# A change to a kernel

A Trainium2 kernel in raw Bass. Each change is traced through the code before it is run; then its result is given, and at the end why.

## The inputs

From the reference program:

~~~python
kernel_name = 'mk_hybrid_d1_jaxref_r4_d95e26'
~~~

The reference program's inputs, by name, type and shape:

~~~text
L0_attn_a_x: float32 [4, 1024, 256]
L0_attn_a_W1: float32 [256, 768]
L0_attn_a_b1: float32 [768]
L0_attn_a_Wp: float32 [256, 256]
L0_attn_a_bp: float32 [256]
L0_attn_b_Wq: float32 [256, 256]
L0_attn_b_Wk: float32 [256, 256]
L0_attn_b_Wv: float32 [256, 256]
L0_attn_b_Wo: float32 [256, 256]
L0_attn_b_last_k_init: float32 [63, 16, 16]
L0_attn_b_last_v_init: float32 [63, 16, 16]
L0_ffn_w_gate: int32 [768, 256]
L0_ffn_w_up: int32 [768, 256]
L0_ffn_w_down: int32 [256, 768]
~~~

## The kernel

This version passes the check below. Parts that the changes do not touch are left out, as marked.

~~~python
from contextlib import ExitStack
import numpy as np
import concourse.bass as bass
from concourse import mybir
P = 128
B, S, E = 4, 1024, 256
HEADS, DH = 16, 16
GROUPS, HG = 4, 4
W = 64
HIDDEN = 768
NT = S // P
HALF = S // 2
KPAD = W + S + W
# ... lines 14 to 17 left out
M_HID = HIDDEN // P
# ... lines 19 to 22 left out
RING = 3
V_FIRST = 3
ALU = mybir.AluOpType
ACT = mybir.ActivationFunctionType
AX = mybir.AxisListType
# ... lines 28 to 30 left out
I32 = mybir.dt.int32
class Plan:
    def __init__(self, causal):
        self.causal = causal
        self.vt = NT if causal else NT + 1
        self.n_j = NT if causal else NT + 1
        self.last = (3, 7) if causal else (4, 8)
        self.opens = (0, 0) if causal else (0, 4)
        self.a_units = [u for i in range(NT) for u in self.units(i, P * (i + 1) if causal else P + W)]
# ... lines 40 to 44 left out
        self.ring = [e for e in self.events if e[0] in "QATB"]
        kinds = ["MD" if e[0] in "MD" else e[0] for e in self.events]
        self.nth = {e: kinds[:n].count(kinds[n]) for n, e in enumerate(self.events)}
        self.slot = {e: (n + 2) % RING for n, e in enumerate(self.ring)}
        self.before = {e: self.ring[n - RING] if n >= RING else None for n, e in enumerate(self.ring)}
# ... lines 50 to 52 left out
    def a_width(self, i):
        return P * (i + 1) if self.causal else P + W
    def queries(self, j):
        if self.causal:
# ... lines 57 to 60 left out
    def order(self, lead):
        events = []
        pe = dve = act = 0.0
        free = [0.0] * RING
# ... lines 65 to 71 left out
        def early(kind, p, n):
            nonlocal pe, dve, act
            events.append((kind, p, n))
            if kind == "Q":
                pe = max(pe, free[-RING]) + 2.7
                act = max(act, pe) + 1.8
                dve = max(dve, act - 0.9) + 1.8
                free.append(act)
                stacked[p, n] = max(dve + 2.0, max(stacked.values(), default=0.0) - 2.0) + 8.5
            else:
                pe += 0.9
                act = max(act, pe) + 0.3
                dve = max(dve, act) + 0.35
        def flush(now, force=lambda e: False):
            nonlocal pe, dve, act
            while later:
# ... lines 88 to 94 left out
                if kind == "T":
                    pe = max(pe, at, free[-RING]) + 0.3
# ... lines 97 to 99 left out
                elif kind == "V":
                    pe = max(pe, at) + 0.0017 * self.b_width(k)
                    if k in self.last:
                        later.append((pe + 0.2, ("C" if g < GROUPS - 1 else "D", g, self.last.index(k))))
                elif kind == "C":
                    act = max(act, at) + 0.5
                    later.append((act + 2.8, ("R", g, k)))
                elif kind == "R":
                    dve = max(dve, at) + 0.15
                    later.append((dve + 2.8, ("M", g, k)))
                elif kind == "M":
                    dve = max(dve, at) + 1.2
                    later.append((dve + 0.1, ("H", g, k)))
                elif kind == "D":
                    dve = max(dve, at) + 4.6
                    later.append((dve + 0.1, ("H", g, k)))
                elif kind == "H":
                    act = max(act, at) + 0.5
                    later.append((act + 1.5, ("K", g, k)))
                elif kind == "K" and (g, k) == (GROUPS - 1, 0):
                    for t in range(4):
                        later.append((at + 3.0 + 0.9 * t, ("O", 0, t)))
# ... lines 122 to 131 stand in the diff
            gb, kb = divmod(b_next, self.n_b)
            start = max(pe, free[-RING])
            a_at = float("inf")
            if ga < GROUPS and (ga < 2 or (ga - 2) in rows_at):
                need = (ga // 2, 1 if self.a_units[ka][0] >= 4 else 0)
                a_at = max(start, stacked.get(need, float("inf")))
            can_b = gb < GROUPS and gb in rows_at and rows_at[gb] <= max(start, act)
            if fill and not can_b and a_at > pe + 0.3:
                early(*fill.pop(0))
                continue
# ... lines 142 to 147 left out
            if can_a and (not can_b or a_work < b_work + lead):
                i, _, heads, _ = self.a_units[ka]
                w = heads * self.a_width(i)
                pe = max(pe, free[-RING], a_at) + 0.05 + 0.12 * heads + 0.00042 * w
# ... lines 152 to 158 left out
            else:
                while b_next == 0 and fill:
                    early(*fill.pop(0))
# ... lines 162 to 166 left out
                pe = max(pe, free[-RING], rows_at[gb]) + 0.05 + 0.08 * heads + 0.00042 * w
# ... lines 168 to 172 left out
                if kb + 1 in self.b_upto:
                    later.append((act + (1.2 if self.causal else 0.1), ("V", gb, j)))
        flush(float("inf"))
        return max(pe, dve, act), events
PLANS = (Plan(True), Plan(False))
A_BASE = (0, GROUPS * PLANS[0].n_a)
B_BASE = (0, GROUPS * PLANS[0].n_b)
V_BASE = (0, GROUPS * PLANS[0].n_j)
A_ALL = A_BASE[1] + GROUPS * PLANS[1].n_a
B_ALL = B_BASE[1] + GROUPS * PLANS[1].n_b
V_ALL = V_BASE[1] + GROUPS * PLANS[1].n_j
# ... lines 184 to 191 stand in the diff
    img_gu = nc.dram_tensor("img_gu", [P, 6144], F32, kind="Internal").ap()
    ones_dram = nc.dram_tensor("ones_dram", [2, HEADS * KPAD], BF16, kind="Internal").ap()
    with ExitStack() as ctx:
        where = [16512]
        def region(size):
            at = where[0]
            where[0] += (size + 31) // 32 * 32
            assert where[0] <= nc.sbuf_usable_end, where[0]
            return at
        def at(name, address, shape, dt):
            return nc.alloc_sbuf_tensor_at(name, shape, dt, offset=address)
        def sb(name, shape, dt):
            n = int(np.prod(shape[1:])) * (2 if dt == BF16 else 4)
            return at(name, region(n), shape, dt)
        def sem(name):
            return ctx.enter_context(nc.semaphore(name))
        ring = ctx.enter_context(nc.psum_tensor("ring", [P, RING, 2, 512], F32))
        opsum = ctx.enter_context(nc.psum_tensor("opsum", [P, 2, 512], F32))
        X = sb("X", [P, NT, E], F32)
        r_xt = region(18432 + 12288)
        xt_hi = at("xt_hi", r_xt, [P, 2, KPAD], F32R)
        xt_lo = at("xt_lo", r_xt + 2 * KPAD * 4, [P, 2, KPAD], F32R)
# ... lines 214 to 224 left out
        raw_i = [at(f"raw_i{i}", r_z + 36864 * i, [P, 3072], I32) for i in range(2)]
        st_hi = [at(f"st_hi{i}", r_z + 36864 * i + 12288, [P, 3072], F32R) for i in range(2)]
        st_lo = [at(f"st_lo{i}", r_z + 36864 * i + 24576, [P, 3072], F32R) for i in range(2)]
# ... lines 228 to 231 left out
        gate = at("gate", r_p, [P, 2, HALF], F32)
        hid = at("hid", r_p + 4096, [P, 2, HALF], F32)
        xn = at("xn", r_p + 28672, [P, 4, E], F32)
        V = sb("V", [P, NT + 1, HEADS, DH, 2], F32)
# ... lines 236 to 239 left out
        w_dn_sb = sb("w_dn_sb", [P, M_HID, 512], F32R)
# ... lines 241 to 243 left out
        x_next = at("x_next", r_o, [P, NT, E], F32)
        ident = sb("ident", [P, P], F32)
        ident_b = sb("ident_b", [P, P], BF16)
        mask_a = [sb("mask_a0", [P, P], BF16), sb("mask_a1", [P, P + W], BF16)]
        mask_b = sb("mask_b", [P, P + W], BF16)
        peak = sb("peak", [P, 2, 32], F32)
        peak_b = sb("peak_b", [32, 2, P], BF16)
        bias_p = sb("bias_p", [P, E], F32)
        bias_qk = sb("bias_qk", [P, 4], F32)
        bias_q4 = sb("bias_q4", [P, 4], F32)
        v_pre = sb("v_pre", [W, E], F32)
        k_pre = sb("k_pre", [P, 2, 3, W], BF16)
        stats = sb("stats", [P, NT, 6], F32)
        mv = sb("mv", [P, NT, 2], F32)
        std = sb("std", [P, NT], F32)
        rstd = sb("rstd", [P, NT], F32)
# ... lines 260 to 265 stand in the diff
        ones_b = at("ones_b", r_p + 8192, [P, 2, 144], BF16)
        bv_col = at("bv_col", r_p + 9216, [P, 2], F32)
        bv_all = at("bv_all", r_p + 9344, [P, 2, P], F32)
        s_small = sem("small_loaded")
        s_raw = [sem("raw_loaded0"), sem("raw_loaded1")]
        s_split = sem("weights_split")
# ... lines 272 to 277 stand in the diff
        go_on = {n: sem(f"go_on_{n}") for n in ("pool", "dve", "act", "pe")}
        out_stored = sem("out_stored")
        x_free = sem("x_free")
        names = {}
        for n in ("x_in qkv_in wp_in gu_in ones_in kpads stats_done aggr_done std_done rstd_done xn_done "
                  "turned xhi_done xlo_done qk_ready qk_evac part_hi part_rest part_mid part_lo stack0 stack1 stack2 "
                  "v_ready v_half v_done masked direct a_ready a_max t_ready peak_hi peak_done peak_rows "
                  "b_ready exp_done pv_done o_copied sums_out0 sums_out1 rsum_done rsum_back0 rsum_back1 "
                  "bcast_done on_f on_hi_done on_lo_done packed0 packed1 x_bias proj_ready res_half res_done "
                  "gu_ready gate_done hid_done h_hi_done h_lo_done table_in").split():
            names[n] = sem(n)
        (x_in, qkv_in, wp_in, gu_in, ones_in, kpads, stats_done, aggr_done, std_done, rstd_done, xn_done,
         turned, xhi_done, xlo_done, qk_ready, qk_evac, part_hi, part_rest, part_mid, part_lo, stack0, stack1, stack2,
         v_ready, v_half, v_done, masked, direct, a_ready, a_max, t_ready, peak_hi, peak_done, peak_rows,
         b_ready, exp_done, pv_done, o_copied, sums_out0, sums_out1, rsum_done, rsum_back0, rsum_back1,
         bcast_done, on_f, on_hi_done, on_lo_done, packed0, packed1, x_bias, proj_ready, res_half, res_done,
         gu_ready, gate_done, hid_done, h_hi_done, h_lo_done, table_in) = names.values()
# ... lines 295 to 298 left out
        totals = {
            x_in: 16, qkv_in: 32, wp_in: 32, gu_in: 64, ones_in: 32, kpads: 2,
            stats_done: 4 * NT, aggr_done: 4 * NT, std_done: 8, rstd_done: 8, xn_done: 4 * NT,
            turned: 8, xhi_done: 8, xlo_done: 8,
# ... lines 303 to 309 left out
            proj_ready: 4 * NT, res_half: 4 * NT, res_done: 4 * NT,
            gu_ready: 24, gate_done: 24, hid_done: 24, h_hi_done: 24, h_lo_done: 24, table_in: 8,
        }
        assert set(totals) == set(names.values())
        first = {x_in: 16, qkv_in: 16, stats_done: NT, aggr_done: NT, std_done: 2, rstd_done: 2, xn_done: NT,
                 turned: 2, xhi_done: 2, xlo_done: 2}
        counted = range(min(s.num for s in totals), max(s.num for s in totals) + 1)
        assert len(counted) == len(totals)
        weights = [(att_a, 2 * 768, False), (att_b, 2 * 768, False), (w_dn, M_HID * 256, True),
# ... lines 319 to 324 left out
        def flat(slot):
            return ring[:, slot, :, :].rearrange("p a c -> p (a c)")
        def heads_of(slot, unit, width):
            return flat(slot).rearrange("p (h c) -> p h c", c=unit[3])[:, 0:unit[2], 0:width]
        def part_of(n):
# ... lines 330 to 332 left out
            return k_part[:, heads, :, cols(h)]
        def proj_bank(t):
            return (ring[:, 2, 0, :], ring[:, 2, 1, :], opsum[:, 0, :])[t % 3]
        def normed(g):
            return osb if g == GROUPS - 1 else onf
        def cols(h):
            return slice(W + HALF * h, W + HALF * h + HALF)
        @block.gpsimd
        def _(pool):
            pool.memset(ident[:], 0.0).then_inc(s_pool, 1)
            pool.memset(mask_f[:], MASKED).then_inc(s_pool, 1)
            pool.wait_ge(s_pool, 1)
            pool.affine_select(out=ident[:], in_=ident[:], compare_op=ALU.not_equal, fill=1.0, base=0,
                               pattern=[[-1, P]], channel_multiplier=1).then_inc(s_pool, 1)
            pool.wait_ge(s_pool, 3)
            pool.affine_select(out=mask_f[:, 0, 0:P], in_=mask_f[:, 0, 0:P], compare_op=ALU.is_gt, fill=0.0,
                               base=0, pattern=[[1, P]], channel_multiplier=-1).then_inc(s_pool, 1)
            for n, lo in ((1, 1), (2, 0)):
                m = mask_f[:, n, :]
                pool.affine_select(out=m, in_=m, compare_op=ALU.is_gt, fill=0.0, base=lo,
                                   pattern=[[-1, P + W]], channel_multiplier=1).then_inc(s_pool, 1)
            pool.wait_ge(s_pool, 6)
            for n, lo in ((1, 1), (2, 0)):
                m = mask_f[:, n, :]
                pool.affine_select(out=m, in_=m, compare_op=ALU.is_ge, fill=MASKED, base=lo + W - 1,
                                   pattern=[[-1, P + W]], channel_multiplier=1).then_inc(s_pool, 1)
            pool.memset(ones_b[:], 1.0).then_inc(s_pool, 1)
            pool.memset(table[:], 0.0).then_inc(s_pool, 1)
            for t in (xt_hi, xt_lo):
                for c in (0, W + S):
                    pool.memset(t[:, :, c:c + W].bitcast(F32), 0.0).then_inc(s_pool, 1)
            pool.memset(V[:], 1.0).then_inc(s_pool, 1)
# ... lines 365 to 370 left out
            with pool.Fori(0, B):
                for a in range(2):
# ... lines 373 to 377 left out
                    if a == 0:
                        pool.wait_ge(x_free, 1)
                        pool.tensor_tensor(X[:], x_next[:], bias_p[:, None, :].to_broadcast([P, NT, E]),
# ... lines 381 to 385 left out
                    for e in plan.events:
# ... lines 387 to 392 left out
                        elif a == 0 and kind == "B" and k + 1 in plan.b_upto:
# ... lines 394 to 401 left out
                    for k in range(12):
# ... lines 403 to 405 left out
                        pool.tensor_tensor(h_lo[:, m, c], hid[:, k % 2, :], h_hi[:, m, c].bitcast(F32),
# ... lines 407 to 409 left out
        def _(dve):
            for n, (_, width, ints) in enumerate(weights):
# ... lines 412 to 415 left out
                if ints:
                    dve.tensor_copy(raw[i][:, 0:width], raw_i[i][:, 0:width]).then_inc(s_split, 1)
                    dve.wait_ge(s_split, 3 * n + 1)
                else:
                    dve.engine_nop().then_inc(s_split, 1)
                if n == 2:
                    src = raw[i][:, 0:width].rearrange("p (m c) -> p m c", m=M_HID)
                    hi, lo = w_dn_sb[:, :, 0:256], w_dn_sb[:, :, 256:512]
                else:
                    src, hi, lo = raw[i][:, 0:width], st_hi[i][:, 0:width], st_lo[i][:, 0:width]
                dve.tensor_copy(hi, src).then_inc(s_split, 1)
                dve.wait_ge(s_split, 3 * n + 2)
                dve.tensor_tensor(lo, src, hi.bitcast(F32), ALU.subtract).then_inc(s_split, 1)
# ... lines 429 to 434 stand in the diff
            dve.tensor_copy(mask_a[1][:], mask_f[:, 1, :]).then_inc(s_split, 1)
            dve.tensor_copy(mask_b[:], mask_f[:, 2, :]).then_inc(s_split, 1)
            for m in range(4):
                dve.tensor_scalar(bias_q4[:, m:m + 1], bias_qk[:, m:m + 1], (QSCALE, 1.0)[m % 2], None,
                                  ALU.mult).then_inc(s_split, 1)
            done = 3 * len(weights) + 8
            dve.tensor_copy(k_pre[:, :, 0, :], k_raw[:]).then_inc(s_split, 1)
            for n in range(2):
                dve.wait_ge(s_split, done + 1)
                src = k_raw[:] if n == 0 else k_res[:, :, 0, :]
                dve.tensor_tensor(k_res[:, :, n, :], src, k_pre[:, :, n, :], ALU.subtract).then_inc(s_split, 1)
                dve.wait_ge(s_split, done + 2)
                dve.tensor_copy(k_pre[:, :, n + 1, :], k_res[:, :, n, :]).then_inc(s_split, 1)
                done += 2
            dve.wait_ge(s_split, done + 1)
            dve.wait_ge(s_bias, 2)
            dve.tensor_tensor(bias_p[:], bias_p[:], ring[:, 0, 0, 0:E], ALU.add).then_inc(s_bias, 1)
# ... lines 452 to 456 left out
            def stats_of(n, t):
                src = x_next if n == 3 else X
                if n < 3:
                    dve.wait_ge(res_done, NT * n + t + 1)
                dve.bn_stats(stats[:, t, :], src[:, t, :]).then_inc(stats_done, 1)
                dve.wait_ge(stats_done, NT * (n % 4) + t + 1)
                dve.bn_aggr(mv[:, t, :], stats[:, t, :]).then_inc(aggr_done, 1)
            def scale(n, h, base):
                src = x_next if n == 3 else X
                dve.wait_ge(std_done, 2 * base + h + 1)
                dve.reciprocal(rstd[:, 4 * h:4 * h + 4], std[:, 4 * h:4 * h + 4]).then_inc(rstd_done, 1)
                dve.wait_ge(rstd_done, 2 * base + h + 1)
                if 2 * base + h:
                    dve.wait_ge(turned, 2 * base + h)
                for t in range(4 * h, 4 * h + 4):
                    dve.tensor_scalar(xn[:, t % 4, :], src[:, t, :], mv[:, t, 0:1], rstd[:, t:t + 1],
                                      ALU.subtract, ALU.mult).then_inc(xn_done, 1)
            def second_part(h, base):
                dve.wait_ge(xhi_done, 2 * base + h + 1)
                dve.tensor_tensor(xt_lo[:, :, cols(h)], ring[:, h, :, :], xt_hi[:, :, cols(h)].bitcast(F32),
                                  ALU.subtract).then_inc(xlo_done, 1)
            def residual(n, t, psum):
                dve.wait_ge(proj_ready, NT * n + t + 1)
                dve.tensor_tensor(X[:, t, :], X[:, t, :], psum[:, 0:E], ALU.add).then_inc(res_half, 1)
                dve.wait_ge(res_half, NT * n + t + 1)
                dve.tensor_tensor(X[:, t, :], X[:, t, :], psum[:, E:2 * E], ALU.add).then_inc(res_done, 1)
# ... lines 483 to 497 left out
            def attention(a):
                plan = PLANS[a]
                for e in plan.events:
# ... lines 501 to 503 left out
                    elif kind == "Q":
# ... lines 505 to 508 left out
                    elif kind == "A":
                        i, h, heads, _ = unit = plan.a_units[k]
                        dve.wait_ge(a_ready, A_BASE[a] + g * plan.n_a + k + 1)
                        dve.tensor_reduce(peak[:, g % 2, :].rearrange("p (h i) -> p h i", i=NT)[:, h:h + heads, i],
                                          heads_of(plan.slot[e], unit, plan.a_width(i)),
                                          AX.X, ALU.max).then_inc(a_max, 1)
                    elif kind == "T":
# ... lines 516 to 519 left out
                        src = ring[0:32, plan.slot[e], 0, 0:P]
                        dve.tensor_scalar(peak_b[:, 0, :], src, -1.0, None, ALU.mult).then_inc(peak_hi, 1)
                        dve.wait_ge(peak_hi, n + 1)
                        dve.scalar_tensor_tensor(out=peak_b[:, 1, :], in0=src, scalar=-1.0,
                                                 in1=peak_b[:, 0, :], op0=ALU.mult,
                                                 op1=ALU.subtract).then_inc(peak_done, 1)
                    elif kind == "R":
                        dve.wait_ge(sums_out[k], 16 * ((GROUPS - 1) * a + g + 1))
                        dve.reciprocal(rsum[:, k, :], sums[:, k, :]).then_inc(rsum_done, 1)
                    elif kind == "M":
# ... lines 530 to 532 left out
                        dve.tensor_tensor(onf[:, k, :], osb[:, k, :], onf[:, k, :], ALU.mult).then_inc(on_f, 1)
                    elif kind == "D":
                        dve.wait_ge(pv_done, V_BASE[a] + plan.n_j * g + plan.last[k] + 1)
# ... lines 536 to 540 left out
                        dve.tensor_tensor(osb[:, k, :], opsum[:, k, :], osb[:, k, :], ALU.mult).then_inc(on_f, 1)
                    elif kind == "O":
# ... lines 543 to 545 left out
                        stats_of(2 * a, k)
                scale(2 * a, 0, 2 * a)
                for t in range(4, NT):
                    residual(2 * a, t, proj_bank(t))
                    stats_of(2 * a, t)
                    if t == 5:
                        second_part(0, 2 * a)
                scale(2 * a, 1, 2 * a)
            def ffn(a):
                n = 2 * a + 1
                for k in range(12):
# ... lines 557 to 563 stand in the diff
                        second_part(1, 2 * a)
                    if k >= 9:
                        residual(n, k - 9, opsum[:, (k - 9) % 2, :])
                        if a == 0:
                            stats_of(n, k - 9)
                    if a == 1 and k >= 8:
                        if k == 8:
                            dve.wait_ge(x_in, 16)
                        stats_of(n, 2 * (k - 8))
                        stats_of(n, 2 * (k - 8) + 1)
                residual(n, 3, opsum[:, 1, :])
                if a == 0:
                    stats_of(n, 3)
                scale(n, 0, n)
                residual(n, 4, opsum[:, 0, :])
                if a == 0:
                    stats_of(n, 4)
                    second_part(0, n)
                    for t in range(5, NT):
                        residual(n, t, opsum[:, t % 2, :])
                        stats_of(n, t)
                    scale(n, 1, n)
                else:
                    second_part(0, n)
                    scale(n, 1, n)
                    residual(n, 5, opsum[:, 1, :])
                    second_part(1, n)
                    for t in range(6, NT):
                        residual(n, t, opsum[:, t % 2, :])
            dve.wait_ge(x_in, 16)
            for t in range(NT):
                dve.bn_stats(stats[:, t, :], x_next[:, t, :]).then_inc(stats_done, 1)
                dve.wait_ge(stats_done, t + 1)
                dve.bn_aggr(mv[:, t, :], stats[:, t, :]).then_inc(aggr_done, 1)
# ... lines 598 to 601 left out
            with dve.Fori(0, B):
                for a in range(2):
                    attention(a)
                    ffn(a)
                end_batch(dve, go_on["dve"])
        @block.scalar
        def _(act):
            act.wait_ge(s_dve, 1)
            def root(h, base):
                act.wait_ge(aggr_done, NT * base + 4 * h + 4)
                act.activation(std[:, 4 * h:4 * h + 4], mv[:, 4 * h:4 * h + 4, 1], ACT.Sqrt,
                               bias=EPS).then_inc(std_done, 1)
            def first_of_turned(h, base):
                act.wait_ge(turned, 2 * base + h + 1)
                act.activation(xt_hi[:, :, cols(h)], ring[:, h, :, :], ACT.Copy).then_inc(xhi_done, 1)
# ... lines 617 to 627 left out
            def attention(a):
                plan = PLANS[a]
                for e in plan.events:
# ... lines 631 to 633 left out
                    elif kind == "Q":
                        for which in range(2):
# ... lines 636 to 641 left out
                            act.activation(t32[:, n % 2, :], ring[:, plan.slot[e], which, :], ACT.Identity,
# ... lines 643 to 647 left out
                        if a == 1 and (g, k) == (0, 0):
                            first_of_turned(1, 1)
                        if (g, k) == (1, 1):
                            load_table(ACT.Exp, 4 * a)
                    elif kind == "B":
# ... lines 653 to 663 left out
                    elif kind == "C":
                        act.wait_ge(pv_done, V_BASE[a] + plan.n_j * g + plan.last[k] + 1)
                        if g:
                            act.wait_ge(on_f, NORMED * a + plan.nth["M", g - 1, k] + 1)
                        elif a == 0:
# ... lines 669 to 672 left out
                    elif kind == "H":
                        mult = ("D" if g == GROUPS - 1 else "M", g, k)
                        act.wait_ge(on_f, NORMED * a + plan.nth[mult] + 1)
# ... lines 676 to 678 left out
                load_table(ACT.Sqrt, 4 * a + 1)
                root(0, 2 * a)
                first_of_turned(0, 2 * a)
                root(1, 2 * a)
                load_table(ACT.Silu, 4 * a + 2)
            def ffn(a):
                n = 2 * a + 1
                def first_part(k):
                    n, m = divmod(k, M_HID)
                    act.wait_ge(hid_done, 12 * a + k + 1)
# ... lines 689 to 701 stand in the diff
                load_table(ACT.Sqrt, 4 * a + 3)
                root(0, n)
                first_of_turned(0, n)
                root(1, n)
                if a == 1:
                    first_of_turned(1, n)
            for h in range(2):
                root(h, 0)
            for h in range(2):
                first_of_turned(h, 0)
            end_batch(act, go_on["act"])
            with act.Fori(0, B):
                for a in range(2):
                    attention(a)
                    ffn(a)
                end_batch(act, go_on["act"])
        @block.tensor
        def _(pe):
            pe.wait_ge(s_raw[1], 32)
            pe.wait_ge(s_bias, 1)
            for k in range(2):
# ... lines 723 to 728 stand in the diff
                    pe.wait_ge(xn_done, NT * base + 4 * h + tt + 1)
                    for k in range(2):
                        last = pe.transpose(ring[:, h, k, P * tt:P * tt + P], xn[:, tt, P * k:P * k + P],
                                            ident[:])
                last.then_inc(turned, 1)
            def qk(a, e):
                _, p, n = e
                if a == 1:
                    pe.wait_ge(xlo_done, 2 + n + 1)
                for which in range(2):
                    m = 2 * p + which
                    dst = ring[:, PLANS[a].slot[e], which, :]
                    for k in range(2):
                        hi = w_qkv[:, 512 * k + P * m:512 * k + P * m + P]
                        lo = w_qkv[:, 1024 + 512 * k + P * m:1024 + 512 * k + P * m + P]
                        pe.matmul(dst, hi, xt_hi[:, k, cols(n)], start=(k == 0), stop=False)
                        pe.matmul(dst, hi, xt_lo[:, k, cols(n)], start=False, stop=False)
                        last = pe.matmul(dst, lo, xt_hi[:, k, cols(n)], start=False, stop=(k == 1))
                    last.then_inc(qk_ready, 1)
            def value(a, t):
# ... lines 749 to 751 left out
                dst = opsum[:, t % 2, :]
                for k in range(2):
                    wv = w_qkv[:, 2048 + 512 * k:2048 + 512 * k + 512]
                    pe.matmul(dst, xt_hi[:, k, c:c + P], wv, start=(k == 0), stop=False)
                    last = pe.matmul(dst[:, 0:E], xt_lo[:, k, c:c + P], wv[:, 0:E], start=False, stop=(k == 1))
                last.then_inc(v_ready, 1)
            def project(a, t):
# ... lines 759 to 762 left out
                if t >= 3:
                    pe.wait_ge(res_done, 2 * NT * a + t - 2)
                dst = proj_bank(t)
                for k in range(2):
                    pe.matmul(dst, on_hi[:, k, P * t:P * t + P], wp_sb[:, k, :], start=(k == 0), stop=False)
                    last = pe.matmul(dst[:, 0:E], on_lo[:, k, P * t:P * t + P], wp_sb[:, k, 0:E],
                                     start=False, stop=(k == 1))
                last.then_inc(proj_ready, 1)
            def attention(a):
# ... lines 772 to 776 left out
                def slot_free(e):
                    if plan.before[e]:
                        kind, g, k = plan.before[e]
# ... lines 780 to 784 left out
                def masks(slot, unit, width, mask):
                    _, _, heads, per = unit
                    w = mask.shape[-1]
                    together = 2 if per == 256 else 1
                    for n in range(0, heads, together):
                        dst = flat(slot)[:, per * n:per * (n + together)]
                        dst = dst.rearrange("p (h c) -> p h c", h=together)[:, :, width - w:width]
                        last = pe.matmul(dst, ident_b[:], mask[:, None, :].to_broadcast([P, together, w]),
                                         start=False, stop=True, skip_group_check=True)
                    return last
                for e in plan.events:
                    kind, g, k = e
                    if kind == "P":
# ... lines 798 to 804 stand in the diff
                            turn(1, 1)
                    elif kind == "A":
                        i, h0, heads, per = unit = plan.a_units[k]
                        if g == 0 and k == 0:
                            pe.wait_ge(stack_in[0], 192 * (a + 1))
                        if g == 0 and i == 4 and h0 == 0:
                            pe.wait_ge(stack_in[1], 192 * (a + 1))
                        if g == 2 and k == 0:
                            pe.wait_ge(stack_in[2], 192 * (a + 1))
                        slot_free(e)
# ... lines 815 to 824 left out
                    elif kind == "T":
                        slot_free(e)
                        pe.wait_ge(a_max, A_BASE[a] + plan.n_a * (g + 1))
                        pe.transpose(ring[0:32, plan.slot[e], 0, 0:P], peak[:, g % 2, :],
                                     ident[:]).then_inc(t_ready, 1)
                    elif kind == "B":
# ... lines 831 to 839 left out
                        for n in range(heads):
                            kk = k_st[:, HG * g + h0 + n, first_key:first_key + P]
                            for c in range(0, w, 512):
                                d = min(512, w - c)
                                last = pe.matmul(flat(plan.slot[e])[:, per * n + c:per * n + c + d], kk,
# ... lines 845 to 847 left out
                        if a == 1:
                            first = q0 - (P * j - W)
                            last = masks(plan.slot[e], unit, w, mask_b[:, first:first + w])
                        last.then_inc(b_ready, 1)
                    elif kind == "V":
# ... lines 853 to 862 left out
                        for bank in range(2):
# ... lines 864 to 866 left out
                            opens, closes = k == plan.opens[bank], k == plan.last[bank]
                            if opens and g > 0:
                                pe.wait_ge(o_copied, COPIED * a + 2 * (g - 1) + bank + 1)
                            for h in range(HG):
                                last = pe.matmul(opsum[32 * h:32 * h + 32, bank, c0 - 512 * bank:c1 - 512 * bank],
                                                 V[:, k, HG * g + h, :, :].rearrange("p d o -> p (d o)"),
                                                 probs[:, jj % 2, h, c0 - q0:c1 - q0],
                                                 start=opens, stop=closes, skip_group_check=True)
                        last.then_inc(pv_done, 1)
                    elif kind == "O":
                        project(a, k)
                for t in range(4, NT):
# ... lines 879 to 903 stand in the diff
                    if t >= 2:
                        pe.wait_ge(res_done, NT * n + t - 1)
                    dst = opsum[:, t % 2, :]
                    for m in range(M_HID):
                        pe.matmul(dst, h_hi[:, m, P * t:P * t + P], w_dn_sb[:, m, :], start=(m == 0), stop=False)
                        last = pe.matmul(dst[:, 0:E], h_lo[:, m, P * t:P * t + P], w_dn_sb[:, m, 0:E],
                                         start=False, stop=(m == M_HID - 1))
                    last.then_inc(proj_ready, 1)
                pe.wait_ge(gu_in, 32 * (a + 1))
                for k in range(12):
                    gate_up(k)
                    if k == 1:
                        turn(1, 2 * a)
                    if k >= 9:
                        down(k - 9)
                down(3)
# ... lines 920 to 937 stand in the diff
            x_rows = x.rearrange("b (t p) e -> b p t e", p=P)
            out_rows = out.rearrange("b (t p) e -> b p t e", p=P)
            for dst, src in ((bias_qk[:], b_qk), (bv_col[:], b_v),
                             (bias_p[:], b_p.partition_broadcast(P)), (v_pre[:], v_init),
                             (k_raw[:, 0, :], k_init[0:P, :]), (k_raw[:, 1, :], k_init[P:2 * P, :])):
                sp.dma_start(dst, src).then_inc(s_small, 16)
            sp.dma_start(x_next[:], x_rows[0]).then_inc(x_in, 16)
            def store(n):
                i = n % 2
                sp.wait_ge(s_split, 3 * n + 3)
                hi, lo = st_hi[i][:].bitcast(F32), st_lo[i][:].bitcast(F32)
                if n < 2:
                    qk = img_qkv[n][:, 0:2048].rearrange("p (s k c) -> p s k c", s=2, k=2)
                    v = img_qkv[n][:, 2048:3072].rearrange("p (k s c) -> p s k c", s=2, k=2)
                    for s, t in enumerate((hi, lo)):
# ... lines 953 to 955 left out
                elif n in (3, 4):
                    dst = img_wp[n - 3].rearrange("p (g s c) -> p s g c", g=2, s=2)
                    for s, t in enumerate((hi, lo)):
                        src = t[:, 0:512].rearrange("p (g c) -> p g c", g=2)
                        for k in range(2):
                            sp.dma_start(dst[:, s, k], src[:, k]).then_inc(s_img[i], 16)
                elif n == 5:
                    for s, t in enumerate((hi, lo)):
# ... lines 964 to 967 left out
            for n, (src, width, ints) in enumerate(weights):
                i = n % 2
                if n >= 2:
                    sp.wait_ge(s_split, 3 * (n - 2) + 3)
                if n == 5:
                    sp.wait_ge(s_bias, 2)
                sp.dma_start((raw_i if ints else raw)[i][:, 0:width], src).then_inc(s_raw[i], 16)
                if n >= 1:
                    store(n - 1)
            store(len(weights) - 1)
            sp.wait_ge(s_pool, 10)
            for r in range(2):
                sp.dma_start(ones_dram[r:r + 1, :].rearrange("o (a c) -> (o a) c", c=288),
# ... lines 981 to 986 stand in the diff
                sp.wait_ge(arrived, 4)
                sp.sem_clear(counted)
                sp.sem_clear(arrived)
                for go in go_on.values():
                    sp.sem_inc(go, 1)
            def load_qkv(a):
                sp.dma_start(w_qkv[:].bitcast(F32), img_qkv[a]).then_inc(qkv_in, 16)
            def load_gu(a, part, groups):
                sp.wait_ge(b_ready, B_BASE[a] + groups * PLANS[a].n_b)
                sp.dma_start(w_gu_sb[:, part, :, :].rearrange("p k c -> p (k c)").bitcast(F32),
                             img_gu[:, 3072 * part:3072 * part + 3072]).then_inc(gu_in, 16)
            def attention(a):
                plan = PLANS[a]
                if a == 1:
                    sp.wait_ge(proj_ready, 2 * NT)
# ... lines 1002 to 1005 left out
                def stack(which, heads, half, part):
                    n = 8 * a + 4 * heads + 2 * (1 if half is None else half) + which
                    sp.wait_ge((part_hi, part_mid, part_lo)[part], n + 1)
                    lo, hi = (0, S) if half is None else (HALF * half, HALF * half + HALF)
                    at_heads = slice(8 * heads, 8 * heads + 8)
                    for blk in range(6):
# ... lines 1012 to 1014 left out
                        if which == 0:
                            dst, src = q_st[rows, at_heads, lo:hi], q_part[:, heads, part, lo:hi]
                        else:
                            c = slice(W + lo - (W if a == 1 and lo == 0 else 0),
                                      W + hi + (W if a == 1 and hi == S else 0))
                            dst, src = k_st[rows, at_heads, c], k_part[:, heads, part, c]
                        sp.dma_start(dst, src).then_inc(stack_in[2 if heads else half], 16)
# ... lines 1022 to 1025 left out
                for e in plan.events:
# ... lines 1027 to 1032 left out
                    elif kind == "C":
                        sp.wait_ge(o_copied, COPIED * a + plan.nth[e] + 1)
                        sp.dma_start(sums[:, k, :], osb[1:P:32, k, :]).then_inc(sums_out[k], 16)
                    elif kind == "R":
# ... lines 1037 to 1040 left out
                    elif kind == "K":
# ... lines 1042 to 1044 left out
                        for dst, src in ((on_hi, o_hi), (on_lo, normed(g))):
                            sp.dma_start(dst[rows, g // 2, c].bitcast(F32),
                                         src[0:P:2, k, :].bitcast(F32)).then_inc(packed[k], 16)
                    elif e == ("B", 2, 1):
                        load_gu(a, 0, 2)
                    elif e == ("B", 3, 1) and a == 0:
# ... lines 1051 to 1054 left out
            next_batch(first)
            sp.sem_inc(out_stored, 32)
            with sp.Fori(0, B) as b:
                sp.wait_ge(out_stored, 32)
                sp.sem_clear(out_stored)
                sp.sem_inc(x_free, 1)
                for a in range(2):
                    attention(a)
                    if a == 1:
                        for k in range(2):
                            sp.wait_ge(packed[k], 256)
# ... lines 1066 to 1075 stand in the diff
           L0_ffn_w_down):
    import concourse.bacc as bacc
    from concourse.bass_utils import run_bass_kernel_spmd
    def halves(w):
        w = np.asarray(w).reshape(-1, 2, 8, DH).transpose(0, 1, 3, 2)
        return w.reshape(w.shape[0], 2, P)
    def rows(w):
        w = np.asarray(w)
        return np.ascontiguousarray(w.reshape(-1, P, w.shape[1]).transpose(1, 0, 2).reshape(P, -1))
    def qkv(q, k, v):
# ... lines 1086 to 1112 left out
    for name, a in data.items():
# ... lines 1114 to 1120 left out
~~~

## The check

Each version is built for the chip and then run in the instruction-level simulator with its race detector on. The run must end, and the outputs must be finite and agree with the reference within bounds. A version can fail by a data race, a semaphore race, a deadlock, NaN or inf, wrong values, a read of memory that it has not written, or a refusal by the build. The simulator fills memory that was never written with NaN and refuses most reads of bytes that still belong to an earlier tile. The race detector takes semaphore waits and drains, with what follows from them, as order. Queue order serves between TensorE's matmuls and transposes, except in the row-tile case below; on another engine it does not order a compute instruction's write after an earlier compute instruction's read, whatever the distance. It also counts as data races, when nothing orders them, two engines on one PSUM bank and 32-partition quadrant, reads included; two matmuls from different row tiles of one tiling mode into one bank and quadrant; and two Pool instructions in which different Q7 cores both read or both write the same 16 partitions, the cores being counted from each operand's start partition. A wait on an engine's compute instruction covers its earlier compute instructions. Most reads of SBUF or PSUM bytes last written under another tensor's name are refused, padding included.

## Change 1, to the kernel above

~~~diff
--- before.py
+++ after.py
@@ -122,10 +122,13 @@
                 elif kind == "O":
                     pe = max(pe, at) + 0.9
                     dve = max(dve, pe) + 1.1
+        after = 2 if self.causal else 0
         early("Q", 0, 0)
-        for t in range(V_FIRST):
+        for t in range(V_FIRST - after):
             early("P", 0, t)
         early("Q", 0, 1)
+        for t in range(V_FIRST - after, V_FIRST):
+            early("P", 0, t)
         fill = [("Q", 1, 0), ("Q", 1, 1)] + [("P", 0, t) for t in range(V_FIRST, self.vt)]
         while a_next < GROUPS * self.n_a or b_next < GROUPS * self.n_b:
             ga, ka = divmod(a_next, self.n_a)
@@ -184,8 +187,7 @@
 VT = (NT, NT + 1)
 VT_BASE = (0, NT)
 COPIED, NORMED = 2 * GROUPS - 2, 2 * GROUPS
-def gu_slot(k):
-    return 2 * k % RING
+GU_SLOT = (0, 2, 0, 2, 1, 0, 2, 1, 0, 2, 1, 0)
 def layers_kernel(nc, x, att_a, att_b, b_qk, b_v, wp_a, wp_b, b_p, w_gu, w_dn, k_init, v_init, out):
     img_qkv = [nc.dram_tensor(f"img_qkv{a}", [P, 3072], F32, kind="Internal").ap() for a in range(2)]
     img_wp = [nc.dram_tensor(f"img_wp{a}", [P, 1024], F32, kind="Internal").ap() for a in range(2)]
@@ -260,6 +262,8 @@
         sums = sb("sums", [P, 2, 16], F32)
         rsum = sb("rsum", [P, 2, 16], F32)
         table = sb("table", [P, 9], F32)
+        second = sb("second", [P, 3], F32)
+        wide = sb("wide", [1, 1], I32)
         k_raw = at("k_raw", r_p, [P, 2, W], F32)
         k_res = at("k_res", r_p + 1024, [P, 2, 2, W], F32)
         mask_f = at("mask_f", r_p + 4096, [P, 3, P + W], F32)
@@ -272,6 +276,7 @@
         s_img = [sem("image_stored0"), sem("image_stored1")]
         s_pool = sem("pool_setup")
         s_bias = sem("value_bias_projected")
+        s_wide = sem("second_part_of_gate_and_up")
         s_dve = sem("dve_setup")
         s_ones = sem("ones_stored")
         arrived = sem("engines_arrived")
@@ -429,6 +434,18 @@
                 if n == 0:
                     dve.wait_ge(s_small, 16 * 6)
                     dve.tensor_copy(bv_all[:], bv_col[:, :, None].to_broadcast([P, 2, P])).then_inc(s_bias, 1)
+            second_lo = st_lo[1][:].bitcast(F32)
+            dve.wait_ge(s_split, 3 * len(weights))
+            dve.tensor_reduce(second[:, 0:1], second_lo, AX.X, ALU.max).then_inc(s_wide, 1)
+            dve.tensor_reduce(second[:, 1:2], second_lo, AX.X, ALU.min).then_inc(s_wide, 1)
+            dve.wait_ge(s_wide, 2)
+            dve.scalar_tensor_tensor(out=second[:, 2:3], in0=second[:, 1:2], scalar=-1.0, in1=second[:, 0:1],
+                                     op0=ALU.mult, op1=ALU.max).then_inc(s_wide, 1)
+            dve.wait_ge(s_wide, 4)
+            dve.tensor_reduce(second[0:1, 0:1], ring[0:1, 0, 1, 0:P], AX.X, ALU.max).then_inc(s_wide, 1)
+            dve.wait_ge(s_wide, 5)
+            dve.tensor_scalar(wide[:], second[0:1, 0:1], 0.0, None, ALU.is_gt).then_inc(s_wide, 1)
+            dve.wait_ge(s_wide, 6)
             dve.wait_ge(s_pool, 15)
             dve.tensor_copy(ident_b[:], ident[:]).then_inc(s_split, 1)
             dve.tensor_copy(mask_a[0][:], mask_f[:, 0, 0:P]).then_inc(s_split, 1)
@@ -557,7 +574,7 @@
                     dve.wait_ge(gate_done, 12 * a + k + 1)
                     if k >= 2:
                         dve.wait_ge(h_lo_done, 12 * a + k - 1)
-                    dve.scalar_tensor_tensor(out=hid[:, k % 2, :], in0=ring[:, gu_slot(k), 1, :],
+                    dve.scalar_tensor_tensor(out=hid[:, k % 2, :], in0=ring[:, GU_SLOT[k], 1, :],
                                              scalar=DEQUANT * DEQUANT, in1=gate[:, k % 2, :],
                                              op0=ALU.mult, op1=ALU.mult).then_inc(hid_done, 1)
                     if k == 1:
@@ -689,13 +706,13 @@
                     act.activation(h_hi[:, m, HALF * n:HALF * n + HALF], hid[:, k % 2, :],
                                    ACT.Copy).then_inc(h_hi_done, 1)
                 for k in range(12):
+                    if k == 2:
+                        first_of_turned(1, 2 * a)
                     act.wait_ge(gu_ready, 12 * a + k + 1)
                     if k >= 2:
                         act.wait_ge(hid_done, 12 * a + k - 1)
-                    act.activation(gate[:, k % 2, :], ring[:, gu_slot(k), 0, :], ACT.Silu,
+                    act.activation(gate[:, k % 2, :], ring[:, GU_SLOT[k], 0, :], ACT.Silu,
                                    scale=DEQUANT).then_inc(gate_done, 1)
-                    if k == 1:
-                        first_of_turned(1, 2 * a)
                     if k:
                         first_part(k - 1)
                 first_part(11)
@@ -723,6 +740,9 @@
                 last = pe.matmul(ring[:, 0, 0, 0:E], bv_all[:, k, :], raw[1][:, E * k:E * k + E],
                                  start=(k == 0), stop=(k == 1))
             last.then_inc(s_bias, 1)
+            pe.wait_ge(s_wide, 3)
+            pe.wait_ge(s_pool, 3)
+            pe.transpose(ring[0:1, 0, 1, 0:P], second[:, 2:3], ident[:]).then_inc(s_wide, 1)
             pe.wait_ge(s_dve, 1)
             def turn(h, base):
                 for tt in range(4):
@@ -798,7 +818,7 @@
                         value(a, k)
                     elif kind == "Q":
                         if a == 1 and (g, k) == (0, 0):
-                            pe.wait_ge(hid_done, 11)
+                            pe.wait_ge(hid_done, 10)
                         slot_free(e)
                         qk(a, e)
                         if a == 1 and (g, k) == (0, 0):
@@ -879,25 +899,28 @@
                     project(a, t)
                     if t == 5:
                         turn(0, 2 * a)
-            def ffn(a):
+            def ffn(a, wide_weights):
                 n = 2 * a + 1
                 def gate_up(k):
                     h, m = divmod(k, M_HID)
                     pe.wait_ge(xlo_done, 4 * a + h + 1)
-                    if k == 1:
+                    before = [n for n in range(k) if GU_SLOT[n] == GU_SLOT[k]]
+                    if before:
+                        pe.wait_ge(hid_done, 12 * a + before[-1] + 1)
+                    elif GU_SLOT[k] == 2:
                         pe.wait_ge(res_done, 2 * NT * a + NT)
-                    if k == 2:
+                    elif GU_SLOT[k] == 1:
                         pe.wait_ge(xlo_done, 4 * a + 2)
-                    if k >= RING:
-                        pe.wait_ge(hid_done, 12 * a + k - 2)
                     for u in range(2):
-                        dst = ring[:, gu_slot(k), u, :]
+                        dst = ring[:, GU_SLOT[k], u, :]
                         f = HIDDEN * u + P * m
                         for kk in range(2):
                             hi, lo = w_gu_sb[:, 0, kk, f:f + P], w_gu_sb[:, 1, kk, f:f + P]
                             pe.matmul(dst, hi, xt_hi[:, kk, cols(h)], start=(kk == 0), stop=False)
-                            pe.matmul(dst, hi, xt_lo[:, kk, cols(h)], start=False, stop=False)
-                            last = pe.matmul(dst, lo, xt_hi[:, kk, cols(h)], start=False, stop=(kk == 1))
+                            last = pe.matmul(dst, hi, xt_lo[:, kk, cols(h)], start=False,
+                                             stop=(kk == 1 and not wide_weights))
+                            if wide_weights:
+                                last = pe.matmul(dst, lo, xt_hi[:, kk, cols(h)], start=False, stop=(kk == 1))
                     last.then_inc(gu_ready, 1)
                 def down(t):
                     pe.wait_ge(h_lo_done, 12 * a + M_HID * (t // 4 + 1))
@@ -920,18 +943,21 @@
                 for t in range(4, NT):
                     down(t)
                     if t == 4:
-                        pe.wait_ge(hid_done, 12 * a + 10)
+                        pe.wait_ge(hid_done, 12 * a + 12)
                         turn(0, n)
                     if t == 5 and a == 1:
-                        pe.wait_ge(hid_done, 12 * a + 12)
                         turn(1, n)
             for h in range(2):
                 turn(h, 0)
             end_batch(pe, go_on["pe"])
+            has_second = pe.value_load(wide[0:1, 0:1], min_val=0, max_val=1)
             with pe.Fori(0, B):
                 for a in range(2):
                     attention(a)
-                    ffn(a)
+                    with pe.If(has_second > 0):
+                        ffn(a, True)
+                    with pe.Else():
+                        ffn(a, False)
                 end_batch(pe, go_on["pe"])
         @block.sync
         def _(sp):
@@ -981,6 +1007,8 @@
                              ones_b[0:64, :, :].rearrange("p a c -> p (a c)")).then_inc(s_ones, 8 * 2)
             sp.wait_ge(s_ones, 32)
             sp.wait_ge(s_dve, 1)
+            late = (stats_done, aggr_done, std_done, rstd_done, xn_done, turned, xhi_done, xlo_done,
+                    proj_ready, res_half, res_done)
             def next_batch(reached):
                 for s, n in reached.items():
                     sp.wait_ge(s, n)
@@ -1066,10 +1094,13 @@
                         sp.dma_start(x_next[:], x_rows[(b + 1) % B]).then_inc(x_in, 16)
                     sp.wait_ge(proj_ready, 2 * NT * a + NT)
                     load_qkv(1 - a)
-                for h in range(2):
-                    sp.wait_ge(res_done, 3 * NT + 4 * (h + 1))
-                    sp.dma_start(out_rows[b, :, 4 * h:4 * h + 4], X[:, 4 * h:4 * h + 4, :]).then_inc(out_stored, 16)
-                next_batch(totals)
+                for s, n in totals.items():
+                    if s not in late:
+                        sp.wait_ge(s, n)
+                sp.wait_ge(res_done, 3 * NT + 4)
+                sp.dma_start(out_rows[b, :, 0:4], X[:, 0:4, :]).then_inc(out_stored, 16)
+                next_batch({s: totals[s] for s in late})
+                sp.dma_start(out_rows[b, :, 4:NT], X[:, 4:NT, :]).then_inc(out_stored, 16)
             sp.wait_ge(out_stored, 32)
 def kernel(L0_attn_a_x, L0_attn_a_W1, L0_attn_a_b1, L0_attn_a_Wp, L0_attn_a_bp, L0_attn_b_Wq, L0_attn_b_Wk,
            L0_attn_b_Wv, L0_attn_b_Wo, L0_attn_b_last_k_init, L0_attn_b_last_v_init, L0_ffn_w_gate, L0_ffn_w_up,
~~~

### Trace

1. Hunks in order.
- `order()`: for the causal plan two of the three first "P" events move behind ("Q",0,1). "P" uses `opsum`, not the ring.
- `GU_SLOT` replaces `gu_slot(k)`: ring slots 0,2,0,2,1,0,2,1,0,2,1,0 for k = 0..11.
- New SBUF: `second` [P,3] fp32 and `wide` [1,1] int32. New semaphore: `s_wide`.
- DVE setup: max and min of `st_lo[1]`, their absolute maximum, a reduce from `ring[0:1, 0, 1, 0:P]`, then a 0/1 flag into `wide`.
- DVE and ACT `ffn`: slot lookup. ACT's `first_of_turned(1, 2 * a)` moves from after gate(1) to the front of k == 2.
- PE setup: one transpose into slot 0, bank 1.
- PE: the Q(0,0) wait drops to `hid_done` 10. `gate_up` gets new waits and an optional third matmul. The turn(0,n) wait rises to 12. `value_load`, `If` and `Else` are added.
- SP: the end of a batch is split. Semaphores outside `late` are waited first, then half 0 is stored, then `next_batch`, then half 1 is stored.

2. Event order. Causal now gives Q00, P0, Q01, P1, P2. `self.ring` keeps only "QATB", so Q00 has slot (0+2)%3 = 2 and Q01 slot 0, as before. P indices still ascend, so the `t % 2` alternation in `value` is kept. Every engine iterates the same `plan.events`. The wait lines of `value` are left out, but an ascending P order keeps any per-t count meaningful. Could the changed cost clock reorder later A and B units? It could, but slots and predecessors are derived from the same list.

3. Setup on DVE. Does `st_lo[1]` hold the gate/up second part, fully written? `img_gu` has 6144 columns, two parts of 3072, and `store(5)` is its store. n = 5 gives i = 1, and `lo = st_lo[i][:, 0:width]` with width 2·1536 = 3072 fills the tile under that same name. `dve.wait_ge(s_split, 3 * len(weights))` follows the last subtract. SP's image store only reads those bytes alongside.

4. The `s_wide` chain. The two reduces bring it to 2 and DVE waits 2. The absolute maximum brings 3. PE waits 3 and its transpose brings 4. DVE waits 4, its reduce brings 5, DVE waits 5, and the flag brings 6. At each wait only one set of increments can meet the value. `second[0:1, 0:1]` is rewritten after the wait for 4, which follows the instruction that read it (3).

5. The identity operand: PE waits `s_pool` 3. The first three increments are the `ident` memset, the `mask_f` memset and the `ident` select. Pool itself stops at `pool.wait_ge(s_pool, 3)` before its fourth, so 3 means all of them.

6. The transpose writes bank 1 of slot 0 on partition 0. The bias product sits in bank 0 of slot 0 and is read later by `dve.tensor_tensor(bias_p[:], ...)`. The banks differ, so neither the zero region nor a bank conflict touches it; the Trainium skill's PSUM page limits both to a bank and quadrant. A [128,1] input transposed to [1,128] has the same form as the existing `peak` transpose. PE overwrites slot 0 in turn(0,0) only after `xn_done`, which DVE raises after waiting `s_wide` 6.

7. Can setup lock up? DVE at `s_wide` 4 needs PE past `s_raw[1]` 32 and `s_bias` 1. Those need weights 1 and 3 and the n = 0 copy. SP's load of n = 5 needs `s_bias` 2, which is PE's matmul, issued before PE's `s_wide` wait. No cycle.

8. `wide` before `value_load`. The flag is followed by `dve.wait_ge(s_wide, 6)`, and DVE's later `xn_done` increments are waited on by PE in turn(h,0), ahead of the load. The word is fully written as int32. The `If`/`Else` form on one engine is taken as builder behaviour.

9. `gate_up` slots, a = 0.
- k=0: slot 0, `xlo_done` 1, so `second_part(0)` has left slot 0.
- k=1: slot 2, `res_done` 8, covering `proj_bank`.
- k=2: slot 0, before[-1] = 0, `hid_done` 1.
- k=3: slot 2, `hid_done` 2.
- k=4: slot 1, no predecessor, `xlo_done` 2, so the turned half 1 has been read.
- k=5..11: predecessors 2,3,4,5,6,7,8, giving waits 3 to 9.

`hid_done` for k implies gate k was read, since DVE waits `gate_done`. For a = 1 the offsets 12, 4 and 16 apply the same way. The comprehension's `n` does not leak into the outer `n`.

10. Does the moved `first_of_turned` make a cycle? PE: gate_up 0 and 1, turn(1), gate_up 2 and 3, then gate_up 4 needs `xlo_done` 4a+2. DVE after hid(1) waits `xhi_done` 4a+2. ACT runs gate(0), gate(1), first_part(0), then `first_of_turned`. Gate(1) needs gate_up 1; first_part(0) needs hid(0). `turned` comes from turn(1), which needs only `xn_done`. All of these precede k = 4. ACT and DVE read slot 1 one after the other while PE fills slots 0 and 2.

11. Tail of `ffn`. Slot 0 is last used by k = 11, so `hid_done` 12a+12 before turn(0,n) is the count required. down(4) already waits `h_lo_done` 12a+12, so no new stall forms. turn(1,n) uses slot 1, last k = 10, covered by the same wait. Q(0,0) of a = 1 uses slot 2, last k = 9, needing 10; PE has passed 12 anyway.

12. Arithmetic. With the flag 0, every `lo` is zero, so the omitted product is zero. The group then closes on `xt_lo` at kk = 1 via `stop=(kk == 1 and not wide_weights)`, and `last` carries the `gu_ready` increment. Both branches raise the same counts, so `totals` still holds.

13. Batch end. Is everything cleared only after its total? All non-`late` totals are waited first, the rest in `next_batch`, then `arrived` 4. `s_wide`, `out_stored` and `x_free` are created before `names`, outside `counted`. None of the non-`late` totals depends on the output store.

14. The store of X[:, 4:NT] now follows the go signals. May Pool overwrite X under it? Pool does `pool.wait_ge(x_free, 1)` before writing X, and SP raises `x_free` only after `sp.wait_ge(out_stored, 32)`, which needs both halves. DVE's residual writes follow Pool's; their wait line is not printed, but PE's projection, needed for `proj_ready`, comes far later and builds on attention. The source bytes are final: `res_done` 32 was waited in `next_batch`. The first half needs 28, and residuals run in t order. The closing `out_stored` wait covers the last batch.

15. Weighing. No printed line leaves a fault. The riskiest new access is the half-1 store running into the next batch, closed by `out_stored` 32 ahead of `x_free`; next is slot reuse at distance two, closed by the `before[-1]` wait. What remains uncertain is the builder's handling of `If`/`Else` and the unprinted lines. The version is expected to pass.

Verdict before the run: it passes the check (chance of passing: 86 in 100).

### Result

The version passed the check.

## Why change 1 passed

A near version failed with a data race:

~~~text
RaceCondition: Single-core race (core 0)
READ(ident_83) without proper synchronization with prior op WRITE(ident_83) which is Pool instruction #8, but this READ is only synchronized with Pool instructions through #4.
Prior Instruction I-116 :  PL TensorScalarAffineSelect out=[dt.float32@ident_83_set:[[128, 128], [1, 128]]] in=[R[Pool_val_1065353216_117], dt.float32@ident_83_set:[[128, 128], [1, 128]]] base=0 pattern=[[-1, 128]] channel_multiplier=1 compare_op=AluOpType.not_equal fill_value=nan  update:S[pool_setup]++1
[cut]
~~~

From that version to this one:

~~~diff
--- before.py
+++ after.py
@@ -742,4 +742,5 @@
             last.then_inc(s_bias, 1)
             pe.wait_ge(s_wide, 3)
+            pe.wait_ge(s_pool, 3)
             pe.transpose(ring[0:1, 0, 1, 0:P], second[:, 2:3], ident[:]).then_inc(s_wide, 1)
             pe.wait_ge(s_dve, 1)
~~~

The easiest place to break was the new setup transpose on PE, which reads `ident[:]` as an operand. Its other waits lead only to DMA, DVE and PE work: `s_raw[1]`, `s_bias` and `pe.wait_ge(s_wide, 3)`. On DVE the `s_wide` steps stand before `dve.wait_ge(s_pool, 15)`, so `s_wide` 3 carries no Pool order.

`pe.wait_ge(s_pool, 3)` supplies it. Pool's first three increments are the `ident` memset, the `mask_f` memset and the `affine_select` on `ident`. Pool then waits for 3 itself before any fourth, so 3 means that `ident` is finished.

The near version lacks only that line. Its message names a READ of `ident_83` against the Pool `TensorScalarAffineSelect` that updates `pool_setup`, with Pool known only through #4 while the write is #8. The reader is not printed; likely it is this transpose, the only one before `pe.wait_ge(s_dve, 1)`. In the kernel before the change, the printed transposes with `ident` all come after that `s_dve` wait, which likely protected them; the lines that raise `s_dve` are left out.

The deciding rule is the check's: semaphore waits, with what follows from them, count as order between engines. The architecture page agrees that engines synchronize only through semaphores.

On a chip. No chip run of this version is shown, and a pass in the simulator leaves that open.

The trace in hindsight. The forecast was right. Step 5 decided it: it counted `s_pool` 3 to the finished select, the very write in the near version's message, though step 15 ranked other accesses as riskier.

The recount agrees: `gate_up` waits 1 and 2 for k = 2 and 3, none on `hid_done` at k = 4, then 3 to 9; `s_wide` 1 to 6; 28 and 32 on `res_done`.

Step 3 rested on left-out lines for the weight list, the width and the `img_gu` store. Step 8 took the `If`/`Else` form as builder behaviour, and step 14 lacked the wait of DVE's residual behind Pool's write of X. The pass settles these for the check; nothing here shows the `If` arm and the `Else` arm both run.

To carry over. When a change adds an early reader of a constant that another engine builds, check that the reader's own waits reach the constant's last write. A wait on a third engine carries that order only if that engine had already waited for the builder, directly or through other engines' waits.
